# A change to a kernel

A Trainium2 kernel in raw Bass for eight cores. Each change is traced through the code before it is run; then its result is given, and at the end why.

## The inputs

From the reference program:

~~~python
kernel_name = 'mk_seq_postln_d1_jaxref_r8_8a362b'
~~~

The reference program's inputs, by name, type and shape, before any split over the cores:

~~~text
L0_attn_x: float32 [16, 512, 128]
L0_attn_Wq: float32 [128, 128]
L0_attn_bq: float32 [128]
L0_attn_Wk: float32 [128, 128]
L0_attn_bk: float32 [128]
L0_attn_Wv: float32 [128, 128]
L0_attn_bv: float32 [128]
L0_attn_Wo: float32 [128, 128]
L0_attn_bo: float32 [128]
L0_attn_Wks: float32 [128]
L0_attn_bks: float32 []
L0_ffn_gate_w: float32 [8, 128]
L0_ffn_w1: float32 [8, 128, 128]
L0_ffn_w2: float32 [8, 128, 128]
L0_ffn_w3: float32 [8, 128, 128]
L0_ffn_w1s: float32 [1, 128, 128]
L0_ffn_w2s: float32 [1, 128, 128]
L0_ffn_w3s: float32 [1, 128, 128]
~~~

## The kernel

This version passes the check below. Parts that the changes do not touch are left out, as marked.

~~~python
from contextlib import ExitStack
import numpy as np
import concourse.bass as bass
from concourse import mybir
ALU = mybir.AluOpType
ACT = mybir.ActivationFunctionType
F32 = mybir.dt.float32
BF16 = mybir.dt.bfloat16
F32R = mybir.dt.float32r
AX_X = mybir.AxisListType.X
CORES = 8
P = 128
BATCH, T, C = 16, 512, 128
SEQS = BATCH // CORES
HEADS = 16
HS = C // HEADS
KEEP = 64
QB = 64
NBLK = T // QB
NCAND = NBLK - 1
TURNS = SEQS * NBLK
EXPERTS = 8
NE = EXPERTS + 1
HIDDEN = 128
TILES = T // P
UNITS = 2
UT = SEQS * TILES // UNITS
UTOK = UT * P
SCALE = 1.0 / HS ** 0.5
EPS = 1e-5
MASKED = -1e30
KVS = 2 * C + 1
HALVES = 2
GRP = 4
SLOTS = HEADS // GRP
PER_BANK = HEADS // HALVES
PAIRS = PER_BANK // 2
VW = C + HS
VRING = 3
KRING = 3
SHARED = EXPERTS
ORDER = [SHARED] + list(range(EXPERTS))
N_UP = UNITS * NE
BIG = -MASKED
CONST_PARTS = [("ident", P), ("before", P), ("seen", P), ("future", P), ("future0", P), ("minus_same", P),
# ... lines 46 to 63 left out
def post_ln_layer(nc, x, x_t, wq_t, bq, w_kvs, b_kvs, wo_t, bo, gate_t, w1, w3, w2, consts, out):
    gate_dram = nc.dram_tensor("gate_dram", (UNITS, EXPERTS, UTOK), F32, kind="Internal").ap()
    with ExitStack() as ctx:
        def sb(name, shape, dt=F32):
            return ctx.enter_context(nc.sbuf_tensor(name, shape, dt))
        def bank(name):
            return ctx.enter_context(nc.psum_tensor(name, [P, 512], F32))
        def sem(name):
            return ctx.enter_context(nc.semaphore(name))
# ... lines 73 to 81 left out
        future_bf = sb("future_bf", [P, P], BF16)
        minus_same_bf = sb("minus_same_bf", [P, P], BF16)
        ones_row = sb("ones_row", [1, 1])
        bq_in_row = sb("bq_in_row", [1, C])
        bq_row = sb("bq_row", [1, C])
        too_many = sb("too_many", [P, 1])
        ones_head = sb("ones_head", [P, GRP, 32])
        wq_in_sb = sb("wq_in_sb", [P, C])
        wq_sb = sb("wq_sb", [P, C])
        bq_sb = sb("bq_sb", [P, 1])
        wkvs_in_sb = sb("wkvs_in_sb", [P, KVS])
        wkvs_sb = sb("wkvs_sb", [P, KVS])
        bias_k_in = sb("bias_k_in", [P, C])
        bias_all = sb("bias_all", [P, KVS])
        bias_new = sb("bias_new", [P, KVS])
        wo_sb = sb("wo_sb", [P, C])
        bo_sb = sb("bo_sb", [P, C])
        gate_w = sb("gate_w", [P, EXPERTS])
# ... lines 100 to 104 left out
        q_hl = sb("q_hl", [P, SEQS, NBLK, 2, QB], F32R)
        q_bf = sb("q_bf", [P, SEQS, T], BF16)
        qbd_hl = sb("qbd_hl", [P, SEQS, NBLK, 2, SLOTS, QB], F32R)
        qbd_bf = sb("qbd_bf", [P, SEQS, NBLK, SLOTS, QB], BF16)
        kvs = sb("kvs", [P, SEQS, 2, KVS])
        vals = sb("vals", [P, SEQS, VRING, GRP * VW])
        kt_hi = sb("kt_hi", [P, SEQS, KRING, P], F32R)
        kt_lo = sb("kt_lo", [P, SEQS, KRING, P], F32R)
        kt_bf = sb("kt_bf", [P, SEQS, KRING, P], BF16)
# ... lines 114 to 116 left out
        perm = sb("perm", [P, KEEP])
# ... lines 118 to 159 left out
        bank_kv = [bank("bank_kv0"), bank("bank_kv1")]
        bank_o = bank("bank_o")
        bank_m = bank("bank_m")
        wq_in, wkvs_in, bias_in, bo_in = sem("wq_in"), sem("wkvs_in"), sem("bias_in"), sem("bo_in")
# ... lines 164 to 170 left out
        q_done, kv_done, tp_done, count_done = sem("q_done"), sem("kv_done"), sem("tp_done"), sem("count_done")
# ... lines 172 to 174 left out
        g_done, u_done, ffn_done = sem("g_done"), sem("u_done"), sem("ffn_done")
        q_ready, kt_ready, exp_done = sem("q_ready"), sem("kt_ready"), sem("exp_done")
        qlo_ready, maxmask_ready = sem("qlo_ready"), sem("maxmask_ready")
        bq_row_ready, bq_done, bq_ready = sem("bq_row_ready"), sem("bq_done"), sem("bq_ready")
        bq_in, qbd_zeroed, wq_ready, wkvs_ready = sem("bq_in"), sem("qbd_zeroed"), sem("wq_ready"), sem("wkvs_ready")
        bias_ready, bias_new_zeroed, bias_new_ready = sem("bias_ready"), sem("bias_new_zeroed"), sem("bias_new_ready")
        x1t_ready, lexp_ready, gate_rows_ready = sem("x1t_ready"), sem("lexp_ready"), sem("gate_rows_ready")
        silu_done, x_hi_ready, w_hi_ready = sem("silu_done"), sem("x_hi_ready"), sem("w_hi_ready")
        wo_in = sem("wo_in")
        tables_ready, ones_zeroed = sem("tables_ready"), sem("ones_zeroed")
        qbf_ready, qhi_ready, q_lo_done = sem("qbf_ready"), sem("qhi_ready"), sem("q_lo_done")
        kvs_ready, ties_done, beats_ready = sem("kvs_ready"), sem("ties_done"), sem("beats_ready")
        perm_ready, mask_ready, max_ready = sem("perm_ready"), sem("mask_ready"), sem("max_ready")
# ... lines 188 to 193 left out
        kt_lo_ready, kt_hi_ready, vals_ready = sem("kt_lo_ready"), sem("kt_hi_ready"), sem("vals_ready")
# ... lines 195 to 197 left out
        N_WEIGHTS = 4
        GROUP = P // GRP
        GROUP_ROWS = [slice(GROUP * g, GROUP * (g + 1)) for g in range(GRP)]
        FIRST = 2
        SPREAD = 16 * SLOTS
        ZEROING = 3
        W_PIECE = NE // 3
        W_PIECES = [(w, slice(e, e + W_PIECE)) for w in range(2) for e in range(0, NE, W_PIECE)]
        W_HI_AT, W_LO_AT = 7, 8
        BY_POOL = (6,)
        def wait(eng, s, count):
            if count > 0:
                eng.wait_ge(s, count)
        def turn_of(i):
            return i % SEQS, i // SEQS
        def cand_of(k):
            return max(k, 1)
        def nth(s, c):
            return SEQS * (c - 1) + s + 1
        def by_head_dim(ap):
            return ap.rearrange("p (g s d) -> p g d s", g=GRP, s=SLOTS)
        def in_rows(ap):
            return ap.rearrange("p (g d s) -> p g d s", g=GRP, s=SLOTS)
        def slot_rows(h):
            return slice(h, P, SLOTS)
        def nth_tile(s, t):
            return SEQS * t + s + 1
        def place(s, t):
            half = TILES // UNITS
            return t // half, half * s + t % half
        def y_bank(s, t):
            return bank_o if (s, t) == (SEQS - 1, TILES - 1) else bank_m
        def mask_of(s, k):
            return mask0[:] if k == 0 else mask[:, s, k - 1, :]
        def banks_of(n):
            return bank_a if n % 2 == 0 else bank_b
        def x_of(n):
            return x1t[:, n // NE, :] if n % NE == 0 else xe[:, n % 2, :]
        block = ctx.enter_context(nc.Block())
        @block.sync
        def _(sp):
            sp.dma_start(xt_sb[:, 0, :], x_t[0]).then_inc(xt_in[0], 16)
            sp.dma_start(wkvs_in_sb[:], w_kvs).then_inc(wkvs_in, 16)
            sp.dma_start(table[:], consts).then_inc(table_in, 16)
            sp.dma_start(xt_sb[:, 1, :], x_t[1]).then_inc(xt_in[1], 16)
            for s in range(SEQS):
                sp.dma_start(xn_sb[:, s], x[s].rearrange("(t p) c -> p t c", p=P)).then_inc(xn_in, 16)
            sp.wait_ge(qbd_zeroed, ZEROING)
            for s in range(SEQS):
                sp.wait_ge(q_ready, s + 1)
                for h in range(SLOTS):
                    sp.dma_start(qbd_bf[slot_rows(h), s, FIRST:NBLK, h, :],
                                 q_bf[slot_rows(h), s, FIRST * QB:T].rearrange("p (k q) -> p k q", q=QB)
                                 ).then_inc(spread_bf_in[s], 16)
                sp.wait_ge(q_lo_done, s + 1)
                for h in range(SLOTS):
                    sp.dma_start(qbd_hl[slot_rows(h), s, FIRST:NBLK, :, h, :].rearrange("p k v q -> p (k v) q").bitcast(F32),
                                 q_hl[slot_rows(h), s, FIRST:NBLK].rearrange("p k v q -> p (k v) q").bitcast(F32)
                                 ).then_inc(spread_hl_in[s], 16)
            sp.dma_start(wo_sb[:], wo_t).then_inc(wo_in, 16)
            for dst, src in [(gate_w[:], gate_t), (w_in[:, 0], w1), (w_in[:, 1], w3), (w2_sb[:], w2)]:
                sp.dma_start(dst, src).then_inc(weights_in, 16)
            for u in range(UNITS):
                sp.wait_ge(gate_rows_ready, u + 1)
                sp.dma_start(gate_dram[u], gate_rows[:]).then_inc(gate_out, 16)
                sp.wait_ge(gate_out, 16 * u + 16)
                if u == 0:
                    sp.wait_ge(w_lo_ready, len(W_PIECES))
                for e in range(EXPERTS):
                    sp.dma_start(gate_b[u][:, e, :], gate_dram[u, e].partition_broadcast(P)).then_inc(gate_in[u][e], 16)
            half = TILES // UNITS
            for u in range(UNITS):
                sp.wait_ge(y_ready, u + 1)
                for s in range(SEQS):
                    sp.dma_start(out[s].rearrange("(t p) c -> p t c", p=P)[:, half * u:half * (u + 1), :],
                                 y_sb[:, u, half * s:half * (s + 1), :]).then_inc(y_out, 16)
            sp.wait_ge(y_out, 16 * UNITS * SEQS)
        @block.gpsimd
        def _(pool):
            pool.memset(minus_half[:], -0.5).then_inc(half_set, 1)
            pool.memset(eps[:], EPS).then_inc(half_set, 1)
            pool.memset(too_many[:], -(KEEP - 0.5) * BIG).then_inc(half_set, 1)
            pool.memset(vals[:], 0.0).then_inc(vals_zeroed, 1)
            pool.memset(qbd_hl[:, 0, FIRST:NBLK].bitcast(F32), 0.0).then_inc(qbd_zeroed, 1)
            pool.memset(qbd_hl[:, 1, FIRST:NBLK - 3].bitcast(F32), 0.0).then_inc(qbd_zeroed, 1)
            pool.wait_ge(half_set, 3)
            pool.wait_ge(vals_zeroed, 1)
            def spread_lo(s):
                shape = [P, FIRST, SLOTS, QB]
                pool.tensor_tensor(
                    qbd_hl[:, s, 0:FIRST, 1], q_hl[:, s, 0:FIRST, 1].unsqueeze(2).to_broadcast(shape),
                    tables["head"].unsqueeze(1).unsqueeze(3).to_broadcast(shape), ALU.mult).then_inc(qlo_ready, 1)
            def chosen(s, c):
                pool.wait_ge(beats_ready, nth(s, c))
                wait(pool, kv_done, nth(s, c) - 1 if c > 1 else s)
                pool.tensor_scalar(perm[:], tables["slot"], wins[:], None, ALU.is_equal).then_inc(perm_ready, 1)
            def max_less_mask(i):
                s, k = turn_of(i)
                if k > 0:
                    pool.wait_ge(mask_ready, nth(s, k))
                for g in range(HALVES):
                    pool.wait_ge(max_ready, HALVES * i + g + 1)
                    wait(pool, b_done, HALVES * (i - 2) + g + 1 if i > 1 else 0)
                    pool.tensor_tensor(maxmask[:, i % 2, g], rowmax[:, i % 2, g].unsqueeze(2).to_broadcast([P, PAIRS, P]),
                                       mask_of(s, k).unsqueeze(1).to_broadcast([P, PAIRS, P]), ALU.add).then_inc(maxmask_ready, 1)
            def spread_values(s, c):
                pool.wait_ge(kvs_ready, nth(s, c))
                wait(pool, o_done, SEQS * (c - VRING) + s + 1 if c > VRING else 0)
                pool.tensor_copy(
                    vals[:, s, c % VRING].rearrange("p (j w) -> p j w", w=VW)[:, :, 0:C].rearrange(
                        "p j (g m) -> p j g m", g=GRP)[:, :, :, 0:HS],
                    kvs[:, s, c % 2, C:2 * C].rearrange("p (g j i) -> p j g i", g=GRP, j=GRP)).then_inc(vals_ready, 1)
            def weigh(i):
                pool.wait_ge(exp_done, HALVES * i + 2)
                e = probs[0:QB, i % 2]
                pool.tensor_tensor(e, e, tables["times"][0:QB, :].unsqueeze(1).to_broadcast([QB, HEADS, QB]),
                                   ALU.mult).then_inc(weighted, 1)
            def inverse_deviation(u, sets, moments_ready, per_unit, added, ready):
                pool.wait_ge(moments_ready, per_unit * (u + 1))
                if sets == 0:
                    wait(pool, x1_ready, u)
                pool.tensor_tensor(var[:, sets], mv[:, sets, :, 1], eps[:], ALU.add).then_inc(added, 1)
                pool.wait_ge(added, u + 1)
                pool.tensor_tensor(rstd[:, sets], var[:, sets], minus_half[:], ALU.pow).then_inc(ready, 1)
            def scale_x(n):
                u, e = n // NE, n % NE
                if e == 0:
                    return
                pool.wait_ge(gate_in[u][ORDER[e]], 16)
                wait(pool, x_lo_ready[n % 2], n // 2)
                pool.tensor_tensor(x_of(n), x1t[:, u, :], gate_b[u][:, ORDER[e], :], ALU.mult).then_inc(xe_ready, 1)
            def lower_x(n):
                pool.wait_ge(x_hi_ready, n + 1)
                pool.tensor_tensor(x_lo[:, n % 2, :], x_of(n), x_hi[:, n % 2, :], ALU.subtract).then_inc(x_lo_ready[n % 2], 1)
            pool.wait_ge(table_in, 16)
            def begin(s):
                pool.wait_ge(q_lo_done, s + 1)
                spread_lo(s)
                spread_values(s, 1)
            begin(0)
            for i in range(TURNS + 2):
# ... lines 339 to 351 left out
                if i in (3, 4):
                    pool.wait_ge(bo_in, 16)
                    pool.wait_ge(xn_in, 16 * SEQS)
                    pool.tensor_tensor(xn_sb[:, i - 3], xn_sb[:, i - 3], bo_sb[:].unsqueeze(1).to_broadcast([P, TILES, C]),
                                       ALU.add).then_inc(res_ready, 1)
                if 0 <= i - W_LO_AT < len(W_PIECES):
                    w, of = W_PIECES[i - W_LO_AT]
                    pool.wait_ge(w_hi_ready, i - W_LO_AT + 1)
                    pool.tensor_tensor(w_lo[:, w, of, :], w_in[:, w, of, :], w_hi[:, w, of, :], ALU.subtract).then_inc(w_lo_ready, 1)
            for n in range(N_UP):
                if n == 3:
# ... lines 363 to 370 left out
        def _(pe):
            def mm(out_, lhs, rhs, start=True, stop=True):
                return pe.matmul(out_, lhs, rhs, start=start, stop=stop, skip_group_check=True)
            m_read = [q_lo_done, 0]
            def use_bank_m(reader, count_after):
                wait(pe, *m_read)
                m_read[:] = reader, count_after
            def turn_bq():
                pe.wait_ge(bq_row_ready, 2)
                mm(bank_o[:, 0:1], bq_row[:], ones_row[:]).then_inc(bq_done, 1)
            def queries(s):
                pe.wait_ge(xt_in[s], 16)
                use_bank_m(q_lo_done, s + 1)
                mm(bank_m[:], wq_sb[:], xt_sb[:, s, :]).then_inc(q_done, 1)
            def project(s, c):
                if c == 1:
                    pe.wait_ge(xt_in[s], 16)
                    mm(bank_kv[s][:, 0:KVS], xt_sb[:, s, 0:P], wkvs_sb[:]).then_inc(kv_done, 1)
                    return
                pe.wait_ge(mask_ready, nth(s, c - 1))
                mm(bank_kv[s][KEEP:P, 0:KVS], xt_sb[:, s, QB * c:QB * (c + 1)], wkvs_sb[:])
                pe.wait_ge(perm_ready, nth(s, c - 1))
                mm(bank_kv[s][0:KEEP, 0:KVS], perm[:], kvs[:, s, (c - 1) % 2, :]).then_inc(kv_done, 1)
            def turn(s, c):
                pe.wait_ge(kvs_ready, nth(s, c))
                pe.transpose(bank_kv[s][:, 3 * P:4 * P], kvs[:, s, c % 2, 2 * C:KVS].to_broadcast([P, P]), ident)
                use_bank_m(kt_lo_ready, nth(s, c))
                pe.transpose(bank_m[:, 0:P], kvs[:, s, c % 2, 0:C], ident).then_inc(tp_done, 1)
            def count(s, c):
                pe.wait_ge(beats_ready, nth(s, c))
                mm(bank_kv[s][:, 3 * P:4 * P], seen_bf[:], beats[:], stop=False)
                mm(bank_kv[s][:, 3 * P:4 * P], ident_bf[:], future_bf[:], start=False).then_inc(count_done, 1)
            def ready_for_a(i):
                s, k = turn_of(i)
                if k < FIRST:
                    pe.wait_ge(qbf_ready, s + 1)
                else:
                    pe.wait_ge(spread_bf_in[s], SPREAD)
                pe.wait_ge(kt_ready, nth(s, cand_of(k)))
                if k > 0:
                    pe.wait_ge(mask_ready, nth(s, k))
                wait(pe, max_ready, HALVES * i)
            def ready_for_b(i):
                s, k = turn_of(i)
                if k < FIRST:
                    pe.wait_ge(qhi_ready, s + 1)
                    pe.wait_ge(qlo_ready, s + 1)
                else:
                    pe.wait_ge(spread_hl_in[s], SPREAD)
                pe.wait_ge(kt_lo_ready, nth(s, cand_of(k)))
                wait(pe, exp_done, HALVES * i)
            def step_a(i, g, n, first):
                s, k = turn_of(i)
                rows, half = GROUP_ROWS[g], g // 2
                if n == 0:
                    return mm(bank_a[half][:], minus_same_bf[rows, :], mask_of(s, k)[rows, :].unsqueeze(1).to_broadcast([GROUP, PAIRS, P]),
                              start=first, stop=False)
                p = n - 1
                at_ = P * (2 * (g % 2) + p)
                return mm(bank_a[half][:, at_:at_ + P], qbd_bf[rows, s, k, 2 * p:2 * p + 2, :].rearrange("p h q -> p (h q)"),
                          kt_bf[rows, s, cand_of(k) % KRING, :], start=False, stop=not first)
            def step_b(i, g, n, first):
                s, k = turn_of(i)
                rows, half = GROUP_ROWS[g], g // 2
                k_, v = ((kt_hi, 0), (kt_hi, 1), (kt_lo, 0))[n]
                return mm(bank_b[half][:, SLOTS * QB * (g % 2):SLOTS * QB * (g % 2 + 1)], k_[rows, s, cand_of(k) % KRING, :],
                          qbd_hl[rows, s, k, v].rearrange("p h q -> p (h q)"), start=first and n == 0, stop=False)
# ... lines 438 to 458 left out
            def subtract_maxima(i):
                for g in range(HALVES):
                    pe.wait_ge(maxmask_ready, HALVES * i + g + 1)
                    for p in range(PAIRS):
                        last = mm(bank_b[g][:, p * P:(p + 1) * P],
                                  maxmask[:, i % 2, g, p], negid_bf[:],
                                  start=False, stop=p == PAIRS - 1)
                    last.then_inc(b_done, 1)
# ... lines 467 to 482 left out
            def project_out(s, t):
                n = nth_tile(s, t)
                pe.wait_ge(attn_ready, SEQS * (2 * t + 1) + s + 1)
                if n == 1:
                    pe.wait_ge(wo_in, 16)
                if n < SEQS * TILES:
                    use_bank_m(z1_ready, n)
                mm(y_bank(s, t)[:, 0:C], attn[:, s].rearrange("p k q -> p (k q)"), wo_sb[:]).then_inc(y_done, 1)
            def turn_x1(u):
                pe.wait_ge(x1_ready, u + 1)
                use_bank_m(x1t_ready, u + 1)
                for t in range(UT):
                    last = pe.transpose(bank_m[:, t * P:(t + 1) * P], x1[:, u, t, :], ident)
                last.then_inc(x1t_done, 1)
            def gate_logits(u):
                use_bank_m(lsub_ready, u + 1)
                for t in range(UT):
                    last = mm(bank_m[:, EXPERTS * t:EXPERTS * (t + 1)], x1t[:, u, t * P:(t + 1) * P], gate_w[:])
                last.then_inc(logit_done, 1)
            def turn_gates(u):
                pe.wait_ge(gate_ready, u + 1)
                use_bank_m(gate_rows_ready, u + 1)
                for t in range(UT):
                    last = pe.transpose(bank_m[0:EXPERTS, t * P:(t + 1) * P], gate[:, t, :], ident)
                last.then_inc(gatet_done, 1)
            def up(n):
                e = ORDER[n % NE]
                if n == 0:
                    pe.wait_ge(max_ready, HALVES * TURNS)
                    pe.wait_ge(w_lo_ready, len(W_PIECES))
                elif n == 1:
                    pe.wait_ge(exp_done, HALVES * TURNS)
                else:
                    pe.wait_ge(hid_ready, n - 1)
                pe.wait_ge(x_lo_ready[n % 2], n // 2 + 1)
                hi, lo = x_hi[:, n % 2, :], x_lo[:, n % 2, :]
                for w, (bank_, done) in enumerate(zip(banks_of(n), (g_done, u_done))):
                    mm(bank_[:], w_hi[:, w, e, :], hi, stop=False)
                    mm(bank_[:], w_hi[:, w, e, :], lo, start=False, stop=False)
                    mm(bank_[:], w_lo[:, w, e, :], hi, start=False).then_inc(done, 1)
            def down(n):
                u, e = n // NE, n % NE
                pe.wait_ge(hid_ready, n + 1)
                if e == 0:
                    pe.wait_ge(mask_ready, nth(SEQS - 1, NCAND))
                    pe.wait_ge(kt_lo_ready, nth(SEQS - 1, NCAND))
                for t in range(UT):
                    last = mm(bank_kv[u][:, t * C:(t + 1) * C], hid[:, n % 2, t * P:(t + 1) * P], w2_sb[:, ORDER[e], :],
                              start=e == 0 and t == 0, stop=e == NE - 1)
                if e == NE - 1:
                    last.then_inc(ffn_done, 1)
            turn_bq()
            pe.wait_ge(wq_ready, 1)
            queries(0)
            pe.wait_ge(wkvs_ready, 2)
            for s in range(SEQS):
                project(s, 1)
# ... lines 540 to 542 left out
            for i in range(TURNS + 2):
# ... lines 544 to 547 left out
                if i <= TURNS:
                    def between():
                        if k < NCAND:
                            count(s, k + 1)
                        pe.wait_ge(tiles_done, HALVES + 2 * HALVES * i if i < TURNS else 2 * HALVES * TURNS)
                    logits(i if i < TURNS else None, i - 1 if i else None, between)
                if i == 0:
# ... lines 555 to 585 left out
                    turn_gates(1)
        @block.scalar
        def _(act):
            act.dma_start(bq_in_row[:], bq.rearrange("c o -> o c")).then_inc(bq_in, 16)
            act.dma_start(wq_in_sb[:], wq_t).then_inc(wq_in, 16)
            act.dma_start(bias_k_in[:], b_kvs[:, 0:C].to_broadcast([P, C])).then_inc(bias_in, 16)
            act.dma_start(bias_all[:, C:KVS], b_kvs[:, C:KVS].to_broadcast([P, KVS - C])).then_inc(bias_in, 16)
            act.dma_start(bo_sb[:], bo.to_broadcast([P, C])).then_inc(bo_in, 16)
            act.wait_ge(half_set, 3)
            act.activation(warm[:], eps[:], ACT.Exp)
            act.wait_ge(wq_in, 16)
            act.activation(in_rows(wq_sb[:]), by_head_dim(wq_in_sb[:]), ACT.Copy).then_inc(wq_ready, 1)
            act.wait_ge(wkvs_in, 16)
            act.activation(in_rows(wkvs_sb[:, 0:C]), by_head_dim(wkvs_in_sb[:, 0:C]), ACT.Copy).then_inc(wkvs_ready, 1)
            act.activation(wkvs_sb[:, C:KVS], wkvs_in_sb[:, C:KVS], ACT.Copy).then_inc(wkvs_ready, 1)
            act.wait_ge(bq_ready, 1)
            def queries(s):
                act.wait_ge(q_done, s + 1)
                act.activation(q_bf[:, s], bank_m[:], ACT.Identity, bias=bq_sb[:])
                act.activation(q_hl[:, s, :, 0, :], bank_m[:].rearrange("p (k q) -> p k q", q=QB), ACT.Identity,
                               bias=bq_sb[:]).then_inc(q_ready, 1)
            def keys(s, c):
                act.wait_ge(tp_done, nth(s, c))
                if c > KRING:
                    act.wait_ge(b_done, HALVES * (SEQS * (c - KRING) + s + 1))
                act.activation(kt_hi[:, s, c % KRING, :], bank_m[:, 0:P], ACT.Copy).then_inc(kt_hi_ready, 1)
                act.activation(kt_bf[:, s, c % KRING, :], bank_m[:, 0:P], ACT.Copy).then_inc(kt_ready, 1)
            def masks(s, c):
                act.wait_ge(count_done, nth(s, c))
                act.activation(mask[:, s, c - 1, :], bank_kv[s][:, 3 * P:4 * P], ACT.Relu, bias=too_many[:],
                               scale=BIG).then_inc(mask_ready, 1)
            def exps(i, g):
                act.wait_ge(b_done, HALVES * i + g + 1)
                act.activation(probs[:, i % 2, PER_BANK * g:PER_BANK * (g + 1)].rearrange("p h q -> p (h q)"),
                               bank_b[g][:], ACT.Exp, scale=SCALE).then_inc(exp_done, 1)
            def norm1(u):
                act.wait_ge(shift_ready, u + 1)
                act.wait_ge(rstd_ready, u + 1)
                for t in range(UT):
                    last = act.activation(x1[:, u, t, :], z1[:, u, t, :], ACT.Identity, bias=shift[:, t:t + 1],
                                          scale=rstd[:, 0, t:t + 1])
                last.then_inc(x1_ready, 1)
            def copy_x1t(u):
                act.wait_ge(x1t_done, u + 1)
                act.wait_ge(kv_done, nth(SEQS - 1, NCAND))
                act.activation(x1t[:, u], bank_m[:], ACT.Copy).then_inc(x1t_ready, 1)
            def exp_gates(u):
                act.wait_ge(lsub_ready, u + 1)
                act.activation(lexp[:], lsub[:], ACT.Exp).then_inc(lexp_ready, 1)
            def copy_gates(u):
                act.wait_ge(gatet_done, u + 1)
                wait(act, gate_out, 16 * u)
                act.activation(gate_rows[:], bank_m[0:EXPERTS, :], ACT.Copy).then_inc(gate_rows_ready, 1)
            def upper_x(n):
                if n < 2:
                    act.wait_ge(qhi_ready, SEQS)
                    act.wait_ge(qlo_ready, SEQS)
                    act.wait_ge(spread_hl_in[n], SPREAD)
                    act.wait_ge(b_done, HALVES * SEQS * FIRST)
                wait(act, u_done, n - 1)
                if n % NE:
                    act.wait_ge(xe_ready, n - n // NE)
                else:
                    act.wait_ge(x1t_ready, n // NE + 1)
                act.activation(x_hi[:, n % 2, :], x_of(n), ACT.Copy).then_inc(x_hi_ready, 1)
            def silu(n):
                act.wait_ge(g_done, n + 1)
                if n < 2:
                    act.wait_ge(o_done, TURNS - 1)
                wait(act, hid_ready, n - 1)
                act.activation(silu_g[:, n % 2], banks_of(n)[0][:], ACT.Silu).then_inc(silu_done, 1)
            queries(0)
            keys(0, 1)
            queries(1)
            for i in range(TURNS + 1):
# ... lines 661 to 668 left out
                for g in range(HALVES):
                    if i >= 1:
                        exps(i - 1, g)
                if i == 12:
                    norm1(0)
                if i == 13:
                    exp_gates(0)
                if i == 14:
                    copy_gates(0)
                if 0 <= i - W_HI_AT < len(W_PIECES):
                    w, of = W_PIECES[i - W_HI_AT]
                    act.wait_ge(weights_in, 16 * N_WEIGHTS)
                    act.activation(w_hi[:, w, of, :], w_in[:, w, of, :], ACT.Copy).then_inc(w_hi_ready, 1)
                if i == 13:
                    upper_x(0)
# ... lines 684 to 696 left out
        @block.vector
        def _(dve):
            dve.memset(ones_head[:], 0.0).then_inc(ones_zeroed, 1)
            dve.memset(ones_row[:], 1.0).then_inc(bq_row_ready, 1)
            dve.memset(bias_new[0:KEEP, :], 0.0).then_inc(bias_new_zeroed, 1)
            dve.memset(qbd_bf[:, :, FIRST:NBLK].rearrange("p s k h q -> p s (k h q)").bitcast(F32), 0.0)
            dve.wait_ge(bq_in, 16)
            dve.tensor_copy(in_rows(bq_row[:]), by_head_dim(bq_in_row[:])).then_inc(bq_row_ready, 1)
            dve.memset(qbd_hl[:, 1, NBLK - 3:NBLK].bitcast(F32), 0.0).then_inc(qbd_zeroed, 1)
            dve.wait_ge(bq_done, 1)
            dve.tensor_copy(bq_sb[:], bank_o[:, 0:1]).then_inc(bq_ready, 1)
            dve.wait_ge(ones_zeroed, 1)
            for j in range(GRP):
                dve.memset(ones_head[:, j, HS * j:HS * (j + 1)], 1.0)
# ... lines 711 to 715 left out
            dve.tensor_copy(minus_same_bf[:], tables["minus_same"])
            dve.tensor_scalar(mask0[:], tables["future0"], BIG, None, ALU.mult).then_inc(tables_ready, 1)
            def spread(from_, to, done):
                shape = [P, FIRST, SLOTS, QB]
                dve.tensor_tensor(to, from_.unsqueeze(2).to_broadcast(shape),
                                  tables["head"].unsqueeze(1).unsqueeze(3).to_broadcast(shape), ALU.mult).then_inc(done, 1)
            def spread_bf(s):
                spread(q_bf[:, s, 0:FIRST * QB].rearrange("p (k q) -> p k q", q=QB), qbd_bf[:, s, 0:FIRST], qbf_ready)
            def spread_hi(s):
                spread(q_hl[:, s, 0:FIRST, 0], qbd_hl[:, s, 0:FIRST, 0], qhi_ready)
            def split_q(s):
                dve.wait_ge(q_ready, s + 1)
                dve.scalar_tensor_tensor(q_hl[:, s, :, 1, :], bank_m[:].rearrange("p (k q) -> p k q", q=QB), bq_sb[:],
                                         q_hl[:, s, :, 0, :], ALU.add, ALU.subtract).then_inc(q_lo_done, 1)
            def split_keys(s, c):
                dve.wait_ge(kt_hi_ready, nth(s, c))
                dve.wait_ge(kt_ready, nth(s, c))
                dve.tensor_tensor(kt_lo[:, s, c % KRING, :], bank_m[:, 0:P], kt_hi[:, s, c % KRING, :],
                                  ALU.subtract).then_inc(kt_lo_ready, 1)
            def candidates(s, c):
                dve.wait_ge(kv_done, nth(s, c))
                if c > 2:
                    dve.wait_ge(vals_ready, nth(s, c - 2))
                bias = bias_all if c == 1 else bias_new
                if c == 2 and s == 0:
                    dve.wait_ge(bias_new_ready, 1)
                dve.tensor_tensor(kvs[:, s, c % 2, :], bank_kv[s][:, 0:KVS], bias[:], ALU.add).then_inc(kvs_ready, 1)
            def ranks(s, c):
                dve.wait_ge(tp_done, nth(s, c))
                own = kvs[:, s, c % 2, 2 * C:KVS]
                others = bank_kv[s][:, 3 * P:4 * P]
                dve.scalar_tensor_tensor(ties[:], others, own, tables["before"], ALU.is_equal, ALU.mult).then_inc(ties_done, 1)
                dve.wait_ge(ties_done, nth(s, c))
                wait(dve, count_done, nth(s, c) - 1)
                wait(dve, perm_ready, min(nth(s, c) - 1, SEQS * (NCAND - 1)))
                dve.scalar_tensor_tensor(beats[:], others, own, ties[:], ALU.is_lt, ALU.add,
                                         accum_out=wins[:]).then_inc(beats_ready, 1)
            def maxima(i):
                wait(dve, maxmask_ready, HALVES * (i - 1))
                for g in range(HALVES):
                    dve.wait_ge(a_done, HALVES * i + g + 1)
                    dve.tensor_reduce(rowmax[:, i % 2, g], bank_a[g][:].rearrange("p (a j) -> p a j", a=PAIRS),
                                      AX_X, ALU.max).then_inc(max_ready, 1)
            def normalise(i):
                s, k = turn_of(i)
                dve.wait_ge(o_done, i + 1)
                dve.reciprocal(rden[:], bank_o[:, QB:2 * QB]).then_inc(rden_done, 1)
                dve.wait_ge(rden_done, i + 1)
                if k >= 2 and k % 2 == 0:
                    dve.wait_ge(y_done, nth_tile(s, k // 2 - 1))
                dve.tensor_tensor(attn[:, s, k % 2, :], bank_o[:, 0:QB], rden[:], ALU.mult).then_inc(attn_ready, 1)
            def residual(s, t):
                u, j = place(s, t)
                n = nth_tile(s, t)
                dve.wait_ge(y_done, n)
                if t == 0:
                    dve.wait_ge(res_ready, s + 1)
                dve.tensor_tensor(z1[:, u, j, :], y_bank(s, t)[:, 0:C], xn_sb[:, s, t, :], ALU.add).then_inc(z1_ready, 1)
            def tile_moments(s, t):
                u, j = place(s, t)
                n = nth_tile(s, t)
                dve.wait_ge(z1_ready, n)
                if s == 0 and t == TILES // UNITS:
                    dve.wait_ge(shift_ready, 1)
                dve.bn_stats(stats[:, 0, j, :], z1[:, u, j, :]).then_inc(stats_done, 1)
                dve.wait_ge(stats_done, n)
                dve.bn_aggr(mv[:, 0, j, :], stats[:, 0, j, :]).then_inc(mv_ready, 1)
            def shift1(u):
                dve.wait_ge(rstd_ready, u + 1)
                wait(dve, x1_ready, u)
                dve.scalar_tensor_tensor(shift[:], mv[:, 0, :, 0], -1.0, rstd[:, 0], ALU.mult, ALU.mult).then_inc(shift_ready, 1)
            def norm2_moments(u):
                dve.wait_ge(ffn_done, u + 1)
                dve.tensor_tensor(z2[:, u], bank_kv[u][:].rearrange("p (t c) -> p t c", c=C), x1[:, u], ALU.add).then_inc(z2_ready, 1)
                dve.wait_ge(z2_ready, u + 1)
                for t in range(UT):
                    dve.bn_stats(stats[:, 1, t, :], z2[:, u, t, :]).then_inc(stats2_done, 1)
                dve.wait_ge(stats2_done, UT * (u + 1))
                for t in range(UT):
                    last = dve.bn_aggr(mv[:, 1, t, :], stats[:, 1, t, :])
                last.then_inc(mv2_ready, 1)
            def norm2(u):
                dve.wait_ge(rstd2_ready, u + 1)
                for t in range(UT):
                    last = dve.tensor_scalar(y_sb[:, u, t, :], z2[:, u, t, :], mv[:, 1, t, 0:1], rstd[:, 1, t:t + 1],
                                             ALU.subtract, ALU.mult)
                last.then_inc(y_ready, 1)
            over_e = [P, UT, EXPERTS]
            over_ee = [P, UT, EXPERTS, EXPERTS]
            GATE_STEPS = 9
            def gates_shift(u):
                logits = bank_m[:, 0:UT * EXPERTS].rearrange("p (t e) -> p t e", e=EXPERTS)
                dve.wait_ge(logit_done, u + 1)
                dve.tensor_reduce(lmax[:], logits, AX_X, ALU.max).then_inc(gate_step, 1)
                dve.wait_ge(gate_step, GATE_STEPS * u + 1)
                dve.tensor_tensor(lsub[:], logits, lmax[:].unsqueeze(2).to_broadcast(over_e),
                                  ALU.subtract).then_inc(lsub_ready, 1)
            def gate_chain(u, ins, at_):
                ins.then_inc(gate_step, 1)
                dve.wait_ge(gate_step, GATE_STEPS * u + at_)
            def pairs_of_scores():
                return score[:].unsqueeze(2).to_broadcast(over_ee), score[:].unsqueeze(3).to_broadcast(over_ee)
            def gates_softmax(u):
                dve.wait_ge(lexp_ready, u + 1)
                gate_chain(u, dve.tensor_reduce(lsum[:], lexp[:], AX_X, ALU.add), 2)
                gate_chain(u, dve.reciprocal(linv[:], lsum[:]), 3)
                gate_chain(u, dve.tensor_tensor(score[:], lexp[:], linv[:].unsqueeze(2).to_broadcast(over_e), ALU.mult), 4)
                other, own = pairs_of_scores()
                gate_chain(u, dve.tensor_tensor(equal[:], other, own, ALU.is_equal), 5)
                ee = equal[:].rearrange("p t e f -> p t (e f)")
                gate_chain(u, dve.tensor_tensor(ee, ee, tables["lower8"].unsqueeze(1).to_broadcast(
                    [P, UT, EXPERTS ** 2]), ALU.mult), 6)
            def gates_choose(u):
                other, own = pairs_of_scores()
                gate_chain(u, dve.tensor_tensor(better[:], other, own, ALU.is_gt), 7)
                gate_chain(u, dve.tensor_tensor(better[:], better[:], equal[:], ALU.add), 8)
                gate_chain(u, dve.tensor_reduce(rank8[:], better[:], AX_X, ALU.add), 9)
                dve.scalar_tensor_tensor(gate[:], rank8[:], 1.5, score[:], ALU.is_lt, ALU.mult).then_inc(gate_ready, 1)
            def lower_x(n):
                dve.wait_ge(x_hi_ready, n + 1)
                dve.tensor_tensor(x_lo[:, n % 2, :], x_of(n), x_hi[:, n % 2, :], ALU.subtract).then_inc(x_lo_ready[n % 2], 1)
            def hidden(n):
                dve.wait_ge(silu_done, n + 1)
                dve.wait_ge(u_done, n + 1)
                dve.tensor_tensor(hid[:, n % 2, :], silu_g[:, n % 2], banks_of(n)[1][:], ALU.mult).then_inc(hid_ready, 1)
            dve.wait_ge(bias_in, 32)
            dve.tensor_copy(in_rows(bias_all[:, 0:C]), by_head_dim(bias_k_in[:])).then_inc(bias_ready, 1)
            dve.wait_ge(bias_ready, 1)
            candidates(0, 1)
            split_q(0)
            spread_bf(0)
            split_keys(0, 1)
            candidates(1, 1)
            spread_hi(0)
            dve.wait_ge(bias_new_zeroed, 1)
            dve.tensor_copy(bias_new[KEEP:P, :], bias_all[KEEP:P, :]).then_inc(bias_new_ready, 1)
            for i in range(TURNS + 2):
                s, k = turn_of(i)
                if i < TURNS and k < NCAND:
# ... lines 855 to 869 left out
                    spread_bf(1)
                    split_keys(1, 1)
                    spread_hi(1)
                if i < TURNS and k + 2 <= NCAND:
                    candidates(s, k + 2)
                if i >= 4 and turn_of(i - 4)[1] % 2 == 1:
                    residual(turn_of(i - 4)[0], turn_of(i - 4)[1] // 2)
                    tile_moments(turn_of(i - 4)[0], turn_of(i - 4)[1] // 2)
# ... lines 878 to 905 left out
def kernel(**inputs):
# ... lines 907 to 926 left out
    for core in range(CORES):
# ... lines 928 to 930 left out
    args = [nc.dram_tensor(n, v.shape, mybir.dt.from_np(v.dtype), kind="ExternalInput").ap() for n, v in maps[0].items()]
    args.append(nc.dram_tensor("out_y", (SEQS, T, C), F32, kind="ExternalOutput").ap())
# ... lines 933 to 936 left out
~~~

## The check

Each version is built for the chip and then run in the instruction-level simulator with its race detector on. The run must end, and the outputs must be finite and agree with the reference within bounds. A version can fail by a data race, a semaphore race, a deadlock, NaN or inf, wrong values, a read of memory that it has not written, or a refusal by the build. The simulator fills memory that was never written with NaN and refuses most reads of bytes that still belong to an earlier tile.

## Change 1, to the kernel above

~~~diff
--- before.py
+++ after.py
@@ -82,18 +82,18 @@
         future_bf = sb("future_bf", [P, P], BF16)
         minus_same_bf = sb("minus_same_bf", [P, P], BF16)
         ones_row = sb("ones_row", [1, 1])
-        bq_in_row = sb("bq_in_row", [1, C])
-        bq_row = sb("bq_row", [1, C])
+        rows_in_sb = sb("rows_in_sb", [1, C + KVS])
+        rows_sb = sb("rows_sb", [1, 2 * C])
         too_many = sb("too_many", [P, 1])
         ones_head = sb("ones_head", [P, GRP, 32])
         wq_in_sb = sb("wq_in_sb", [P, C])
         wq_sb = sb("wq_sb", [P, C])
-        bq_sb = sb("bq_sb", [P, 1])
+        cols = sb("cols", [P, 3])
+        bq_sb, bk_sb, bks_all = cols[:, 0:1], cols[:, 1:2], cols[:, 2:3]
+        bks_new = sb("bks_new", [P, 1])
         wkvs_in_sb = sb("wkvs_in_sb", [P, KVS])
         wkvs_sb = sb("wkvs_sb", [P, KVS])
-        bias_k_in = sb("bias_k_in", [P, C])
-        bias_all = sb("bias_all", [P, KVS])
-        bias_new = sb("bias_new", [P, KVS])
+        bias_v = sb("bias_v", [P, C])
         wo_sb = sb("wo_sb", [P, C])
         bo_sb = sb("bo_sb", [P, C])
         gate_w = sb("gate_w", [P, EXPERTS])
@@ -175,9 +175,9 @@
         g_done, u_done, ffn_done = sem("g_done"), sem("u_done"), sem("ffn_done")
         q_ready, kt_ready, exp_done = sem("q_ready"), sem("kt_ready"), sem("exp_done")
         qlo_ready, maxmask_ready = sem("qlo_ready"), sem("maxmask_ready")
-        bq_row_ready, bq_done, bq_ready = sem("bq_row_ready"), sem("bq_done"), sem("bq_ready")
-        bq_in, qbd_zeroed, wq_ready, wkvs_ready = sem("bq_in"), sem("qbd_zeroed"), sem("wq_ready"), sem("wkvs_ready")
-        bias_ready, bias_new_zeroed, bias_new_ready = sem("bias_ready"), sem("bias_new_zeroed"), sem("bias_new_ready")
+        rows_ready, cols_done, cols_ready = sem("rows_ready"), sem("cols_done"), sem("cols_ready")
+        one_set, rows_in, qbd_zeroed, wq_ready, wkvs_ready = sem("one_set"), sem("rows_in"), sem("qbd_zeroed"), sem("wq_ready"), sem("wkvs_ready")
+        bks_new_zeroed, bks_new_ready = sem("bks_new_zeroed"), sem("bks_new_ready")
         x1t_ready, lexp_ready, gate_rows_ready = sem("x1t_ready"), sem("lexp_ready"), sem("gate_rows_ready")
         silu_done, x_hi_ready, w_hi_ready = sem("silu_done"), sem("x_hi_ready"), sem("w_hi_ready")
         wo_in = sem("wo_in")
@@ -289,7 +289,7 @@
                     tables["head"].unsqueeze(1).unsqueeze(3).to_broadcast(shape), ALU.mult).then_inc(qlo_ready, 1)
             def chosen(s, c):
                 pool.wait_ge(beats_ready, nth(s, c))
-                wait(pool, kv_done, nth(s, c) - 1 if c > 1 else s)
+                wait(pool, kv_done, nth(s, c) + 1 if nth(s, c) > 1 else 0)
                 pool.tensor_scalar(perm[:], tables["slot"], wins[:], None, ALU.is_equal).then_inc(perm_ready, 1)
             def max_less_mask(i):
                 s, k = turn_of(i)
@@ -301,12 +301,16 @@
                     pool.tensor_tensor(maxmask[:, i % 2, g], rowmax[:, i % 2, g].unsqueeze(2).to_broadcast([P, PAIRS, P]),
                                        mask_of(s, k).unsqueeze(1).to_broadcast([P, PAIRS, P]), ALU.add).then_inc(maxmask_ready, 1)
             def spread_values(s, c):
-                pool.wait_ge(kvs_ready, nth(s, c))
+                pool.wait_ge(kvs_ready, 2 * nth(s, c))
                 wait(pool, o_done, SEQS * (c - VRING) + s + 1 if c > VRING else 0)
-                pool.tensor_copy(
+                if c == 1 and s == 0:
+                    pool.wait_ge(bias_in, 16)
+                by_group = "p (g j i) -> p j g i"
+                pool.tensor_tensor(
                     vals[:, s, c % VRING].rearrange("p (j w) -> p j w", w=VW)[:, :, 0:C].rearrange(
                         "p j (g m) -> p j g m", g=GRP)[:, :, :, 0:HS],
-                    kvs[:, s, c % 2, C:2 * C].rearrange("p (g j i) -> p j g i", g=GRP, j=GRP)).then_inc(vals_ready, 1)
+                    kvs[:, s, c % 2, C:2 * C].rearrange(by_group, g=GRP, j=GRP),
+                    bias_v[:].rearrange(by_group, g=GRP, j=GRP), ALU.add).then_inc(vals_ready, 1)
             def weigh(i):
                 pool.wait_ge(exp_done, HALVES * i + 2)
                 e = probs[0:QB, i % 2]
@@ -375,9 +379,12 @@
             def use_bank_m(reader, count_after):
                 wait(pe, *m_read)
                 m_read[:] = reader, count_after
-            def turn_bq():
-                pe.wait_ge(bq_row_ready, 2)
-                mm(bank_o[:, 0:1], bq_row[:], ones_row[:]).then_inc(bq_done, 1)
+            def turn_rows():
+                pe.wait_ge(one_set, 1)
+                pe.wait_ge(rows_ready, 1)
+                mm(bank_o[:, 0:1], rows_sb[:, 0:C], ones_row[:])
+                mm(bank_o[:, 1:2], rows_sb[:, C:2 * C], ones_row[:])
+                mm(bank_o[:, 2:3], rows_in_sb[:, 3 * C:3 * C + 1].to_broadcast([1, P]), ones_row[:]).then_inc(cols_done, 1)
             def queries(s):
                 pe.wait_ge(xt_in[s], 16)
                 use_bank_m(q_lo_done, s + 1)
@@ -392,7 +399,7 @@
                 pe.wait_ge(perm_ready, nth(s, c - 1))
                 mm(bank_kv[s][0:KEEP, 0:KVS], perm[:], kvs[:, s, (c - 1) % 2, :]).then_inc(kv_done, 1)
             def turn(s, c):
-                pe.wait_ge(kvs_ready, nth(s, c))
+                pe.wait_ge(kvs_ready, 2 * nth(s, c))
                 pe.transpose(bank_kv[s][:, 3 * P:4 * P], kvs[:, s, c % 2, 2 * C:KVS].to_broadcast([P, P]), ident)
                 use_bank_m(kt_lo_ready, nth(s, c))
                 pe.transpose(bank_m[:, 0:P], kvs[:, s, c % 2, 0:C], ident).then_inc(tp_done, 1)
@@ -531,7 +538,7 @@
                               start=e == 0 and t == 0, stop=e == NE - 1)
                 if e == NE - 1:
                     last.then_inc(ffn_done, 1)
-            turn_bq()
+            turn_rows()
             pe.wait_ge(wq_ready, 1)
             queries(0)
             pe.wait_ge(wkvs_ready, 2)
@@ -586,30 +593,41 @@
                     turn_gates(1)
         @block.scalar
         def _(act):
-            act.dma_start(bq_in_row[:], bq.rearrange("c o -> o c")).then_inc(bq_in, 16)
+            act.dma_start(rows_in_sb[:, 0:C], bq.rearrange("c o -> o c")).then_inc(rows_in, 16)
+            act.dma_start(rows_in_sb[:, C:C + KVS], b_kvs).then_inc(rows_in, 16)
             act.dma_start(wq_in_sb[:], wq_t).then_inc(wq_in, 16)
-            act.dma_start(bias_k_in[:], b_kvs[:, 0:C].to_broadcast([P, C])).then_inc(bias_in, 16)
-            act.dma_start(bias_all[:, C:KVS], b_kvs[:, C:KVS].to_broadcast([P, KVS - C])).then_inc(bias_in, 16)
+            act.dma_start(bias_v[:], b_kvs[:, C:2 * C].to_broadcast([P, C])).then_inc(bias_in, 16)
             act.dma_start(bo_sb[:], bo.to_broadcast([P, C])).then_inc(bo_in, 16)
             act.wait_ge(half_set, 3)
             act.activation(warm[:], eps[:], ACT.Exp)
+            act.wait_ge(rows_in, 32)
+            act.activation(rows_sb[:].rearrange("p (g d s) -> p g d s", g=2 * GRP, s=SLOTS),
+                           rows_in_sb[:, 0:2 * C].rearrange("p (g s d) -> p g d s", g=2 * GRP, s=SLOTS), ACT.Copy).then_inc(rows_ready, 1)
             act.wait_ge(wq_in, 16)
             act.activation(in_rows(wq_sb[:]), by_head_dim(wq_in_sb[:]), ACT.Copy).then_inc(wq_ready, 1)
             act.wait_ge(wkvs_in, 16)
             act.activation(in_rows(wkvs_sb[:, 0:C]), by_head_dim(wkvs_in_sb[:, 0:C]), ACT.Copy).then_inc(wkvs_ready, 1)
             act.activation(wkvs_sb[:, C:KVS], wkvs_in_sb[:, C:KVS], ACT.Copy).then_inc(wkvs_ready, 1)
-            act.wait_ge(bq_ready, 1)
+            act.wait_ge(cols_ready, 1)
             def queries(s):
                 act.wait_ge(q_done, s + 1)
-                act.activation(q_bf[:, s], bank_m[:], ACT.Identity, bias=bq_sb[:])
+                act.activation(q_bf[:, s], bank_m[:], ACT.Identity, bias=bq_sb)
                 act.activation(q_hl[:, s, :, 0, :], bank_m[:].rearrange("p (k q) -> p k q", q=QB), ACT.Identity,
-                               bias=bq_sb[:]).then_inc(q_ready, 1)
+                               bias=bq_sb).then_inc(q_ready, 1)
             def keys(s, c):
                 act.wait_ge(tp_done, nth(s, c))
                 if c > KRING:
                     act.wait_ge(b_done, HALVES * (SEQS * (c - KRING) + s + 1))
-                act.activation(kt_hi[:, s, c % KRING, :], bank_m[:, 0:P], ACT.Copy).then_inc(kt_hi_ready, 1)
-                act.activation(kt_bf[:, s, c % KRING, :], bank_m[:, 0:P], ACT.Copy).then_inc(kt_ready, 1)
+                act.activation(kt_hi[:, s, c % KRING, :], bank_m[:, 0:P], ACT.Identity, bias=bk_sb).then_inc(kt_hi_ready, 1)
+                act.activation(kt_bf[:, s, c % KRING, :], bank_m[:, 0:P], ACT.Identity, bias=bk_sb).then_inc(kt_ready, 1)
+            def candidates(s, c):
+                act.wait_ge(kv_done, nth(s, c))
+                if c > 2:
+                    act.wait_ge(vals_ready, nth(s, c - 2))
+                if c == 2 and s == 0:
+                    act.wait_ge(bks_new_ready, 1)
+                act.activation(kvs[:, s, c % 2, 2 * C:KVS], bank_kv[s][:, 2 * C:KVS], ACT.Identity, bias=bks_new[:]).then_inc(kvs_ready, 1)
+                act.activation(kvs[:, s, c % 2, 0:2 * C], bank_kv[s][:, 0:2 * C], ACT.Copy).then_inc(kvs_ready, 1)
             def masks(s, c):
                 act.wait_ge(count_done, nth(s, c))
                 act.activation(mask[:, s, c - 1, :], bank_kv[s][:, 3 * P:4 * P], ACT.Relu, bias=too_many[:],
@@ -669,6 +687,8 @@
                 for g in range(HALVES):
                     if i >= 1:
                         exps(i - 1, g)
+                if i < TURNS and turn_of(i)[1] + 2 <= NCAND:
+                    candidates(turn_of(i)[0], turn_of(i)[1] + 2)
                 if i == 12:
                     norm1(0)
                 if i == 13:
@@ -697,14 +717,12 @@
         @block.vector
         def _(dve):
             dve.memset(ones_head[:], 0.0).then_inc(ones_zeroed, 1)
-            dve.memset(ones_row[:], 1.0).then_inc(bq_row_ready, 1)
-            dve.memset(bias_new[0:KEEP, :], 0.0).then_inc(bias_new_zeroed, 1)
+            dve.memset(ones_row[:], 1.0).then_inc(one_set, 1)
+            dve.memset(bks_new[0:KEEP, :], 0.0).then_inc(bks_new_zeroed, 1)
             dve.memset(qbd_bf[:, :, FIRST:NBLK].rearrange("p s k h q -> p s (k h q)").bitcast(F32), 0.0)
-            dve.wait_ge(bq_in, 16)
-            dve.tensor_copy(in_rows(bq_row[:]), by_head_dim(bq_in_row[:])).then_inc(bq_row_ready, 1)
             dve.memset(qbd_hl[:, 1, NBLK - 3:NBLK].bitcast(F32), 0.0).then_inc(qbd_zeroed, 1)
-            dve.wait_ge(bq_done, 1)
-            dve.tensor_copy(bq_sb[:], bank_o[:, 0:1]).then_inc(bq_ready, 1)
+            dve.wait_ge(cols_done, 1)
+            dve.tensor_copy(cols[:], bank_o[:, 0:3]).then_inc(cols_ready, 1)
             dve.wait_ge(ones_zeroed, 1)
             for j in range(GRP):
                 dve.memset(ones_head[:, j, HS * j:HS * (j + 1)], 1.0)
@@ -725,21 +743,17 @@
                 spread(q_hl[:, s, 0:FIRST, 0], qbd_hl[:, s, 0:FIRST, 0], qhi_ready)
             def split_q(s):
                 dve.wait_ge(q_ready, s + 1)
-                dve.scalar_tensor_tensor(q_hl[:, s, :, 1, :], bank_m[:].rearrange("p (k q) -> p k q", q=QB), bq_sb[:],
+                dve.scalar_tensor_tensor(q_hl[:, s, :, 1, :], bank_m[:].rearrange("p (k q) -> p k q", q=QB), bq_sb,
                                          q_hl[:, s, :, 0, :], ALU.add, ALU.subtract).then_inc(q_lo_done, 1)
             def split_keys(s, c):
                 dve.wait_ge(kt_hi_ready, nth(s, c))
                 dve.wait_ge(kt_ready, nth(s, c))
-                dve.tensor_tensor(kt_lo[:, s, c % KRING, :], bank_m[:, 0:P], kt_hi[:, s, c % KRING, :],
-                                  ALU.subtract).then_inc(kt_lo_ready, 1)
-            def candidates(s, c):
-                dve.wait_ge(kv_done, nth(s, c))
-                if c > 2:
-                    dve.wait_ge(vals_ready, nth(s, c - 2))
-                bias = bias_all if c == 1 else bias_new
-                if c == 2 and s == 0:
-                    dve.wait_ge(bias_new_ready, 1)
-                dve.tensor_tensor(kvs[:, s, c % 2, :], bank_kv[s][:, 0:KVS], bias[:], ALU.add).then_inc(kvs_ready, 1)
+                dve.scalar_tensor_tensor(kt_lo[:, s, c % KRING, :], bank_m[:, 0:P], bk_sb, kt_hi[:, s, c % KRING, :],
+                                         ALU.add, ALU.subtract).then_inc(kt_lo_ready, 1)
+            def first_candidates(s):
+                dve.wait_ge(kv_done, nth(s, 1))
+                dve.tensor_scalar(kvs[:, s, 1, 2 * C:KVS], bank_kv[s][:, 2 * C:KVS], bks_all, None, ALU.add).then_inc(kvs_ready, 1)
+                dve.tensor_copy(kvs[:, s, 1, 0:2 * C], bank_kv[s][:, 0:2 * C]).then_inc(kvs_ready, 1)
             def ranks(s, c):
                 dve.wait_ge(tp_done, nth(s, c))
                 own = kvs[:, s, c % 2, 2 * C:KVS]
@@ -838,17 +852,15 @@
                 dve.wait_ge(silu_done, n + 1)
                 dve.wait_ge(u_done, n + 1)
                 dve.tensor_tensor(hid[:, n % 2, :], silu_g[:, n % 2], banks_of(n)[1][:], ALU.mult).then_inc(hid_ready, 1)
-            dve.wait_ge(bias_in, 32)
-            dve.tensor_copy(in_rows(bias_all[:, 0:C]), by_head_dim(bias_k_in[:])).then_inc(bias_ready, 1)
-            dve.wait_ge(bias_ready, 1)
-            candidates(0, 1)
+            dve.wait_ge(cols_ready, 1)
+            dve.wait_ge(bks_new_zeroed, 1)
+            dve.tensor_copy(bks_new[KEEP:P, :], cols[KEEP:P, 2:3]).then_inc(bks_new_ready, 1)
+            first_candidates(0)
             split_q(0)
             spread_bf(0)
             split_keys(0, 1)
-            candidates(1, 1)
+            first_candidates(1)
             spread_hi(0)
-            dve.wait_ge(bias_new_zeroed, 1)
-            dve.tensor_copy(bias_new[KEEP:P, :], bias_all[KEEP:P, :]).then_inc(bias_new_ready, 1)
             for i in range(TURNS + 2):
                 s, k = turn_of(i)
                 if i < TURNS and k < NCAND:
@@ -870,8 +882,6 @@
                     spread_bf(1)
                     split_keys(1, 1)
                     spread_hi(1)
-                if i < TURNS and k + 2 <= NCAND:
-                    candidates(s, k + 2)
                 if i >= 4 and turn_of(i - 4)[1] % 2 == 1:
                     residual(turn_of(i - 4)[0], turn_of(i - 4)[1] // 2)
                     tile_moments(turn_of(i - 4)[0], turn_of(i - 4)[1] // 2)
~~~

### Trace

1. The diff in order.
   - Buffers: `rows_in_sb` [1, 385], `rows_sb` [1, 256], `cols` [P, 3] (`bq_sb`, `bk_sb`, `bks_all`), `bks_new` and `bias_v` replace the old bias rows and `bias_all`, `bias_new`.
   - Semaphores: `rows_ready`, `cols_done`, `cols_ready`, `one_set`, `rows_in`, `bks_new_*`.
   - Pool `chosen`: new `kv_done` count. `spread_values`: waits for `2 * nth`, adds `bias_v`.
   - PE `turn_rows`: three matmuls into `bank_o` columns 0, 1, 2. `turn`: waits for `2 * nth`.
   - ACT: two row loads, a permuting copy into `rows_sb`, key bias through `ACT.Identity`, `candidates` moved here.
   - DVE: copies `cols`, builds `bks_new`, runs `first_candidates`, adds `bk_sb` in `split_keys`, loses `candidates`.

2. Space. `bias_all` and `bias_new` were 1028 bytes each per partition and `bias_k_in` 512. The additions are 1540 + 1024 + 512 + a few bytes, against removed rows of 1024 more. The total shrinks.

3. `kvs_ready` now has two producers. Can a wait be met by the wrong increments? DVE `first_candidates(0)` gives 1 and 2, and `first_candidates(1)` gives 3 and 4. ACT `candidates(0, 2)` has nth 3 and gives 5 and 6, after `kv_done` >= 3. That third project needs `perm_ready` 1, which needs `beats_ready` 1, from `ranks(0, 1)`. `ranks` stands in the DVE loop, after both `first_candidates`, on a strict FIFO whose semaphore chain then crosses Pool and PE. ACT cannot run ahead. The last trip, nth(1, 7) = 14, waits for 28 after fourteen pairs. The counts agree.

4. Does DVE read scores that ACT now writes without a wait? `ranks` reads `kvs[:, s, c % 2, 2 * C:KVS]` after `tp_done` nth. PE raises that in `turn`, after `kvs_ready` >= 2·nth. The chain covers it.

5. Overwriting `kvs`. For c = 3, s = 0 ACT writes slot 1, last used by c = 1. Pool's read is covered by `vals_ready` nth(0, 1) = 1. The reads by PE's `turn(0, 1)` and the perm matmul of `project(0, 2)` precede `kv_done` 5 in PE order, and `ranks(0, 1)` precedes through beats, perm and project. For c = 2 slot 0 is fresh.

6. `perm` reuse. DVE used to wait on `kv_done` in `candidates` before the next `ranks`; that implied order is gone. `chosen` with nth n now waits for `kv_done` >= n + 1. The projects at nth 1 and 2 use no perm; the one that read perm n − 1 is number n + 1. For n = 2 that is 3, `project(0, 2)`; for n = 12 it is 13. The count is exact. The old DVE order already demanded that this project finish before the next `ranks`, so no new cycle arises.

7. PSUM `bank_kv`. ACT reads columns 0:257 after `kv_done`. PE's next write into that bank, the transpose at 384:512, waits for `kvs_ready` of both ACT instructions, and DVE reads only after that. The next `project` waits for `mask_ready`, further along the chain. No two engines meet there.

8. Can ACT block at `candidates(0, 2)` on PE? It needs `project(0, 2)`, which needs `mask_ready` 1 and `perm_ready` 1. The call of `masks` lies in left-out lines, as does PE's call of `project`. The printed place follows `exps(i - 1, g)`, and nothing printed makes `project` wait on later ACT work.

9. `turn_rows`. `one_set` covers `ones_row`; `rows_ready` follows `rows_in` >= 32 on ACT, so `rows_in_sb` is loaded. Element 3·C = 384 is C + 2·C, the score bias. Three `first_mm` matmuls share a bank; the Trainium skill says (PSUM) that `first_mm` clears bits and not data, and no group continues, so columns 0 and 1 survive. DVE reads after `cols_done`, whose increment is on the last matmul.

10. Who gives `rows_sb` its order? The weights go through `in_rows(wq_sb[:])` as "p (g d s) -> p g d s", from `by_head_dim`, "p (g s d) -> p g d s". So row 32g + 4d + s holds source column 32g + 8s + d. The new copy writes `rows_sb[:].rearrange("p (g d s) -> p g d s", g=2 * GRP, s=SLOTS)`, shape [1, 8, 8, 4]. It reads `"p (g s d) -> p g s d"`, shape [1, 8, 4, 8]. Is the second a transposed view? No: the right side repeats the order of the left, so it is contiguous, as is the output.

11. Following the elements. Both patterns cover 256 contiguous values, so streaming them pairwise gives `rows_sb[j] = rows_in_sb[j]`. At j = 1 (g 0, d 0, s 1) the weights hold source column 8, while the bias holds column 1. At j = 4 (d 1, s 0) the weights hold column 1, and the bias column 4. Only positions such as 0 and 31 of each group agree.

12. Where it goes. `bq_sb` enters `q_bf`, `q_hl` and `split_q`; `bk_sb` enters `kt_hi`, `kt_bf` and `kt_lo`. The wrong query bias changes q·k by a term that differs per key, so softmax does not cancel it. A key bias wrong by a fixed vector adds q·Δ, the same for every key of a query, and cancels in the softmax. The query error stays finite and reaches attention, and from there the gates. No printed line reorders `cols`.

13. Could the builder stop it instead? [1, 8, 8, 4] against [1, 8, 4, 8] have equal element counts but unequal shapes. The Trainium skill does not say whether an ACTIVATE with such operands is refused. The SBUF page describes each operand as its own start and step/count pairs, so the encoding permits it.

14. The V and score biases. `bias_v` is in source order, as is `kvs[..., C:2 * C]`, and both use `by_group`; the Pool waits for `bias_in` 16 once. `bks_new` is zero on rows 0:64 and biased on 64:128; kept rows carry their score bias already, and V and K stay raw in `kvs`. These agree.

15. Weighing. The synchronisation closes everywhere printed. The fault in steps 10 to 12 is certain on every schedule: the bias rows are not permuted as the weights are. The forecast is finite wrong values, given that the drawn query bias is non-zero; a shape refusal at build is the lesser possibility.

Verdict before the run: it gives wrong values (chance of passing: 6 in 100).

### Result

The version passed the check. It also gave the right result on a Trainium2 chip.

## Why change 1 passed

A near version failed with a data race:

~~~text
RaceCondition: Single-core race (core 0)
WRITE(perm) without proper synchronization with prior op READ(perm) which is PE instruction #27, but this WRITE is only synchronized with PE instructions through #25.
Prior Instruction I-444 :  PE Matmult wait:S[perm_ready]>=1 out=[dt.float32@bank_kv0_set:[[512, 64], [1, 257]]] in=[dt.float32@kvs_set+257:[[1028, 128], [1, 257]], dt.float32@perm_set:[[64, 128], [1, 64]]] start_tensor_calc=True stop_tensor_calc=True tile_size=(128, 64) tile_position=(0, 0)  update:S[kv_done]++1
[cut]
~~~

From that version to this one:

~~~diff
--- before.py
+++ after.py
@@ -290,5 +290,5 @@
             def chosen(s, c):
                 pool.wait_ge(beats_ready, nth(s, c))
-                wait(pool, kv_done, nth(s, c) - 1 if c > 1 else s)
+                wait(pool, kv_done, nth(s, c) + 1 if nth(s, c) > 1 else 0)
                 pool.tensor_scalar(perm[:], tables["slot"], wins[:], None, ALU.is_equal).then_inc(perm_ready, 1)
             def max_less_mask(i):
~~~

The riskiest place is `perm`, a single buffer that `chosen` on Pool rewrites while PE may still read it. The `perm` of number n−1 is read by the project whose `kv_done` count is n+1, because the two `project(s, 1)` calls use no `perm`.

Before this change the short wait, `nth(s, c) - 1 if c > 1 else s`, was covered by DVE. Its `candidates` for count n+1 waited for `kv_done` ahead of `ranks` for n, which raises `beats_ready`. The change moves `candidates` to ACT, so that cover goes.

The near version kept the short wait. Its message names the pair: the WRITE of `perm` against PE's READ in I-444. That matmul waits for `perm_ready` >= 1 and writes `bank_kv0`, so it is `project(0, 2)`. The write is `chosen(1, 1)`, likely, being the next after the first. It asked for `kv_done` >= 1, while I-444 brings count 3.

The passing line asks for `nth(s, c) + 1`, that is 3 at n=2 and 13 at n=12. The rule, from code and message: a rewrite must be ordered after its last reader; where no other order covers that, it must wait for a count that includes the reader. Both the simulator run and the chip run gave the right result.

The trace in hindsight. Step 10 went wrong, and steps 11, 12, 13 and 15 rest on it. It quotes the source view as ending in "p g s d". The printed line is `rows_in_sb[:, 0:2 * C].rearrange("p (g s d) -> p g d s", g=2 * GRP, s=SLOTS)`, the same transposing view as `by_head_dim`, only with eight groups for two rows of 128.

Reading that line again shows [1, 8, 8, 4] on both sides, so step 13's unequal shapes do not exist either. At j = 1 the bias holds source column 8, as the weights do; at j = 4 it holds column 1. Query and key biases are therefore permuted as the weights are, and step 12's wrong query bias falls away.

Step 6 did reach the deciding wait and counted it correctly, n + 1. It said that an implied DVE order was gone, but did not make it the main risk. Steps 2 to 5, 7, 9 and 14 stand on recount.

To carry over. When a reader or waiter moves to another engine, recount each wait that its old queue order had covered, as for a single-buffer `perm`. Before calling a permuted copy wrong, copy both rearrange strings letter by letter and compare the two shapes.
